# A change to a kernel

A Trainium2 kernel in raw Bass. Each change is traced through the code before it is run; then its result is given, and at the end why.

## The inputs

From the reference program:

~~~python
kernel_name = 'mk_seq_postln_d2_jaxref_r8_98fd07'
~~~

The reference program's inputs, by name, type and shape:

~~~text
L0_attn_hidden_states: float32 [1, 1024, 512]
L0_attn_w_q_down: float32 [512, 192]
L0_attn_w_q_up_nope: float32 [192, 4096]
L0_attn_w_q_up_rope: float32 [192, 2048]
L0_attn_w_kv_down: float32 [512, 64]
L0_attn_w_k_rope: float32 [512, 64]
L0_attn_w_uk: float32 [4096, 64]
L0_attn_w_uv: float32 [4096, 64]
L0_attn_w_out: float32 [4096, 512]
L0_ffn_W: float32 [512, 512]
L0_ffn_b: float32 [512]
L0_ffn_A: float32 [64, 512]
L0_ffn_B: float32 [512, 64]
L0_ffn_gate_w: float32 [4, 512]
L0_ffn_gate_b: float32 [4]
L1_attn_w_qkv: float32 [1536, 512]
L1_attn_q_ln_w: float32 [512]
L1_attn_q_ln_b: float32 [512]
L1_attn_k_ln_w: float32 [512]
L1_attn_k_ln_b: float32 [512]
L1_attn_w_out: float32 [512, 512]
L1_ffn_ln_w: float32 [512]
L1_ffn_gate_w: float32 [1792, 512]
L1_ffn_up_w: float32 [1792, 512]
L1_ffn_down_w: float32 [512, 1792]
~~~

## The kernel

This version passes the check below. Parts that the changes do not touch are left out, as marked.

~~~python
from contextlib import ExitStack
import numpy as np
import concourse.bass as bass
from concourse import mybir
F32 = mybir.dt.float32
F32R = mybir.dt.float32r
BF16 = mybir.dt.bfloat16
ACT = mybir.ActivationFunctionType
ALU = mybir.AluOpType
AX = mybir.AxisListType
P = 128
S = 1024
D = 512
ST = S // P
DK = D // P
# ... lines 16 to 31 left out
    def sb(self, name, shape, dt=F32):
        return self.ctx.enter_context(self.nc.sbuf_tensor(name, shape, dt))
    def ps(self, name, shape, dt=F32):
        return self.ctx.enter_context(self.nc.psum_tensor(name, shape, dt))
    def sem(self, name):
        return self.ctx.enter_context(self.nc.semaphore(name))
# ... lines 38 to 42 left out
        last = pe.matmul(out, l, r, start=start and n == 0, stop=stop and n == len(terms) - 1)
# ... lines 44 to 46 left out
        al = Alloc(nc, ctx)
# ... lines 48 to 55 left out
        tr = [al.ps(f"tr{i}", [P, DK, P]) for i in range(2)]
        pj = [al.ps(f"pj{i}", [P, BANK]) for i in range(4)]
        pc = al.ps("pc", [P, ST, KVL])
        x_in, wd_in = [al.sem(f"a_x_in{n}") for n in range(2)], al.sem("a_wd_in")
# ... lines 60 to 63 left out
        ckv_ps, done = al.sem("a_ckv_ps"), al.sem("a_done")
# ... lines 65 to 67 left out
            def _(sp):
                x = io["x"].rearrange("b (j p) d -> p (b j) d", p=P)
                for n in range(2):
                    sp.dma_start(keep.x[:, 4 * n:4 * n + 4, :], x[:, 4 * n:4 * n + 4, :]).then_inc(x_in[n], 16)
                rope = io["w_k_rope"].rearrange("(k p) n -> p k n", p=P)
                kv = io["w_kv_down"].rearrange("(k p) n -> p k n", p=P)
                sp.dma_start(wd_f[:, :, 0:QL], io["w_q_down"].rearrange("(k p) n -> p k n", p=P)).then_inc(wd_in, 16)
                for n in range(2):
                    at = QL + n * P
                    sp.dma_start(wd_f[:, :, at:at + 64], kv).then_inc(wd_in, 16)
                sp.dma_start(wd_f[:, :, QL + 64:QL + 128], rope).then_inc(wd_in, 16)
                sp.dma_start(wd_f[:, :, QL + 192:QL + 224], rope[:, :, 32:64]).then_inc(wd_in, 16)
                sp.dma_start(wd_f[:, :, QL + 224:QL + 256], rope[:, :, 0:32]).then_inc(wd_in, 16)
                sp.dma_start(keep.cos[:], io["cos"]).then_inc(wd_in, 16)
                sp.dma_start(keep.sin[:], io["sin"]).then_inc(wd_in, 16)
            @block.gpsimd
            def _(pool):
                pool.memset(keep.ident[:], 0.0).then_inc(const_ok, 1)
                pool.memset(keep.ident_b[:], 0.0).then_inc(const_ok, 1)
                pool.memset(keep.mask[:], 0.0).then_inc(const_ok, 1)
                pool.memset(keep.mask_t[:], 0.0).then_inc(const_ok, 1)
                pool.wait_ge(const_ok, 4)
                for m in (keep.ident, keep.ident_b):
                    pool.affine_select(out=m[:], in_=m[:], compare_op=ALU.not_equal, fill=1.0, base=0,
                                       pattern=[[-1, P]], channel_multiplier=1).then_inc(const_ok, 1)
                pool.affine_select(out=keep.mask[:], in_=keep.mask[:], compare_op=ALU.is_ge, fill=NEG, base=0,
                                   pattern=[[-1, P]], channel_multiplier=1).then_inc(const_ok, 1)
                pool.affine_select(out=keep.mask_t[:], in_=keep.mask_t[:], compare_op=ALU.is_ge, fill=NEG, base=0,
                                   pattern=[[1, P]], channel_multiplier=-1).then_inc(const_ok, 1)
# ... lines 97 to 175 left out
def stage_mla(nc, io, keep):
    with ExitStack() as ctx:
        al = Alloc(nc, ctx)
# ... lines 179 to 250 left out
        with nc.Block() as block:
            @block.sync
            def _(sp):
                load_q(sp, 0)
                load_k(sp, 0)
                load_o(sp, 0)
                def pair(p, more):
                    if more:
                        sp.wait_ge(wt_ps, p + 1)
                        sp.wait_ge(wlat_ps, p + 1)
                        sp.wait_ge(wsplit, 4 * p + 4)
                        load_q(sp, p + 1)
                        load_k(sp, p + 1)
                        sp.wait_ge(wo_ps, p + 1)
                        load_o(sp, p + 1)
                pair(0, True)
                with sp.Fori(1, PAIRS - 1) as p:
                    pair(p, True)
# ... lines 269 to 316 left out
                def turn(p, n):
                    pe.wait_ge(pnorm, NS * p + n + 1)
                    for g, (m, j0, nb) in enumerate(groups):
                        if m == n:
                            from_one(pe, pt_ev, NG * p + g - 1)
                            for b in range(nb):
                                last = pe.transpose(tb[g % 2][:, b, :], probs[n % 4][:, (j0 + b) * P:(j0 + b + 1) * P],
                                                    keep.ident[:])
                            last.then_inc(pt_ps, 1)
# ... lines 326 to 511 left out
            def _(pool):
# ... lines 513 to 532 left out
class Norm:
    def __init__(self, al, name, n):
        self.n = n
        self.st, self.mv = al.sb(name + "_st", [P, n, 6]), al.sb(name + "_mv", [P, n, 2])
        self.sd, self.rs = al.sb(name + "_sd", [P, n]), al.sb(name + "_rs", [P, n])
        self.st_ok, self.mv_ok, self.ve_ok, self.sd_ok, self.rs_ok, self.x_ok = (
            al.sem(f"{name}_{s}") for s in ("st", "mv", "ve", "sd", "rs", "x"))
    def stats(self, dve, t, x):
        dve.bn_stats(self.st[:, t, :], x).then_inc(self.st_ok, 1)
        dve.wait_ge(self.st_ok, t + 1)
        dve.bn_aggr(self.mv[:, t, :], self.st[:, t, :]).then_inc(self.mv_ok, 1)
    def variance(self, dve, eps=1e-5):
        dve.wait_ge(self.mv_ok, self.n)
        dve.tensor_scalar(self.sd[:], self.mv[:, :, 1], eps, None, ALU.add).then_inc(self.ve_ok, 1)
    def root(self, act):
        act.wait_ge(self.ve_ok, 1)
        act.activation(self.sd[:], self.sd[:], ACT.Sqrt).then_inc(self.sd_ok, 1)
    def inverse(self, dve):
        dve.wait_ge(self.sd_ok, 1)
        dve.reciprocal(self.rs[:], self.sd[:]).then_inc(self.rs_ok, 1)
        dve.wait_ge(self.rs_ok, 1)
    def apply(self, dve, t, x):
        dve.tensor_scalar(x, x, self.mv[:, t, 0:1], self.rs[:, t:t + 1], ALU.subtract, ALU.mult).then_inc(self.x_ok, 1)
RANKS = (8, 16, 32, 64)
MR = RANKS[-1]
NR = len(RANKS)
CLIP = 8.0
HD1 = 16
SCALE1 = HD1 ** -0.5
def stage_route(nc, io, keep):
    with ExitStack() as ctx:
        al = Alloc(nc, ctx)
        w_f, ag_f, b_f = al.sb("c_w", [P, DK, D]), al.sb("c_ag", [MR + NR, D]), al.sb("c_b", [P, DK, MR])
        bias, gate_b = al.sb("c_bias", [P, D]), al.sb("c_gate_b", [P, NR])
        wT_h, wT_l = al.sb("wT_h", [P, DK, D], F32R), al.sb("wT_l", [P, DK, D], F32R)
        agT_h, agT_l = al.sb("agT_h", [P, DK, MR + NR], F32R), al.sb("agT_l", [P, DK, MR + NR], F32R)
        bT_h, bT_l = al.sb("bT_h", [MR, DK, P], F32R), al.sb("bT_l", [MR, DK, P], F32R)
        xT_h, xT_l = al.sb("x1T_h", [P, DK, S], F32R), al.sb("x1T_l", [P, DK, S], F32R)
        ag = al.sb("ag", [P, ST, MR + NR])
        top, less, gate = al.sb("top", [P, ST]), al.sb("less", [P, ST, NR]), al.sb("gate", [P, ST, NR])
        loT_h, loT_l = al.sb("loT_h", [MR, ST, P], F32R), al.sb("loT_l", [MR, ST, P], F32R)
        tr = [al.ps(f"c_tr{i}", [P, DK, P]) for i in range(2)]
        pag = [al.ps(f"c_ag{i}", [P, 4, MR + NR]) for i in range(2)]
        po = [al.ps(f"c_po{i}", [P, D]) for i in range(4)]
        n1, n2 = Norm(al, "n1", ST), Norm(al, "n2", ST)
        names = "w_in b_in tr_ps tr_h tr_l ag_ps ag_ev route biased out_ps out_ev"
        w_in, b_in, tr_ps, tr_h, tr_l, ag_ps, ag_ev, route, biased, out_ps, out_ev = (
            al.sem("c_" + n) for n in names.split())
        jobs = [([w_f[:, t, k * P:(k + 1) * P] for k in range(DK)], (wT_h, wT_l), slice(t * P, (t + 1) * P)) for t in range(DK)]
        jobs += [([ag_f[:, k * P:(k + 1) * P] for k in range(DK)], (agT_h, agT_l), slice(0, MR + NR))]
        jobs += [([b_f[:, t, :] for t in range(DK)], (bT_h, bT_l), slice(0, P))]
        JX = len(jobs)
# ... lines 585 to 588 left out
        def shape(n):
            src, dst, cols = jobs[n]
            return src[0].shape[0], src[0].shape[1]
        with nc.Block() as block:
            @block.sync
            def _(sp):
                sp.dma_start(w_f[:], io["L0_ffn_W"].rearrange("(t p) n -> p t n", p=P)).then_inc(w_in, 16)
                sp.dma_start(ag_f[0:MR, :], io["L0_ffn_A"]).then_inc(w_in, 16)
                sp.dma_start(ag_f[MR:MR + NR, :], io["L0_ffn_gate_w"]).then_inc(w_in, 16)
# ... lines 598 to 604 stand in the diff
            def _(pe):
                def turn(n):
                    rows, cols = shape(n)
                    if n >= 2:
                        pe.wait_ge(tr_l, n - 1)
                    for b, src in enumerate(jobs[n][0]):
                        last = pe.transpose(tr[n % 2][0:cols, b, 0:rows], src, keep.ident[0:rows, 0:rows])
                    last.then_inc(tr_ps, 1)
# ... lines 613 to 654 left out
            def _(act):
                def split(n):
                    rows, cols = shape(n)
                    act.wait_ge(tr_ps, n + 1)
                    dst = jobs[n][1][0]
                    act.copy(dst[:, :, jobs[n][2]], tr[n % 2][0:cols, :, 0:rows]).then_inc(tr_h, 1)
# ... lines 661 to 672 left out
            def _(dve):
                def split(n):
                    rows, cols = shape(n)
                    dst_h, dst_l = jobs[n][1]
                    dve.wait_ge(tr_h, n + 1)
                    dve.tensor_tensor(dst_l[:, :, jobs[n][2]], tr[n % 2][0:cols, :, 0:rows],
                                      dst_h[:, :, jobs[n][2]].bitcast(F32), ALU.subtract).then_inc(tr_l, 1)
# ... lines 680 to 690 left out
                scores = ag[:, :, MR:MR + NR]
# ... lines 692 to 718 left out
                for j in range(ST):
                    n2.apply(dve, j, keep.x[:, j, :])
            @block.gpsimd
            def _(pool):
                pool.wait_ge(b_in, 32)
                for j in range(ST):
                    pool.wait_ge(tr_ps, JX + j + 1)
                    pool.tensor_tensor(keep.x[:, j, :], keep.x[:, j, :], bias[:], ALU.add).then_inc(biased, 1)
def stage_qkv(nc, io, keep):
    with ExitStack() as ctx:
        al = Alloc(nc, ctx)
        xT_h, xT_l = al.sb("x2T_h", [P, DK, S], F32R), al.sb("x2T_l", [P, DK, S], F32R)
        NW = 3 * D // P
        wT_h, wT_l = al.sb("wqkvT_h", [P, DK, 3 * D], F32R), al.sb("wqkvT_l", [P, DK, 3 * D], F32R)
        tr = [al.ps(f"d_tr{i}", [P, DK, P]) for i in range(2)]
        po = [al.ps(f"d_po{i}", [P, D]) for i in range(4)]
        nq = Norm(al, "nqk", 2 * ST)
        names = "tr_ps tr_h tr_l out_ps clip scaled_q scaled_k done"
        tr_ps, tr_h, tr_l, out_ps, clip, scaled_q, scaled_k, done = (al.sem("d_" + n) for n in names.split())
        jobs = [([keep.x[:, j, k * P:(k + 1) * P] for k in range(DK)], xT_h, xT_l, slice(j * P, (j + 1) * P)) for j in range(ST)]
        jobs += [([keep.wqkv[:, t, k * P:(k + 1) * P] for k in range(DK)], wT_h, wT_l, slice(t * P, (t + 1) * P)) for t in range(NW)]
# ... lines 740 to 745 stand in the diff
                for n, (src, h, l, cols) in enumerate(jobs):
                    if n >= 2:
                        pe.wait_ge(tr_l, n - 1)
                    for k in range(DK):
                        last = pe.transpose(tr[n % 2][:, k, :], src[k], keep.ident[:])
                    last.then_inc(tr_ps, 1)
# ... lines 752 to 763 left out
            def _(act):
                for n, (src, h, l, cols) in enumerate(jobs):
                    act.wait_ge(tr_ps, n + 1)
                    act.copy(h[:, :, cols], tr[n % 2][:]).then_inc(tr_h, 1)
                nq.root(act)
            @block.vector
            def _(dve):
                for n, (src, h, l, cols) in enumerate(jobs):
                    dve.wait_ge(tr_h, n + 1)
                    dve.tensor_tensor(l[:, :, cols], tr[n % 2][:], h[:, :, cols].bitcast(F32), ALU.subtract).then_inc(tr_l, 1)
                for n, (j, c) in enumerate(order):
                    dve.wait_ge(out_ps, n + 1)
                    dve.tensor_scalar(dest[c][:, j, :], po[n % 4][:], CLIP, -CLIP, ALU.min, ALU.max).then_inc(clip, 1)
# ... lines 777 to 803 stand in the diff
HG = 4
GROUPS = H1 // HG
EX = 16
# ... lines 807 to 822 left out
def m_step(n):
    return n % HG, ST - 1 - n // HG
def chunk_cols(c):
    j, half = CHUNKS[c]
# ... lines 827 to 833 stand in the diff
                order.append(("m", m))
                m_cols += (m_step(m)[1] + 1) * P
# ... lines 836 to 838 left out
        if c >= 1:
            order.append(("pv", c - 1))
    order += [("m", n) for n in range(m, M_STEPS if with_m else 0)]
    return order + [("pv", len(CHUNKS) - 1)]
# ... lines 843 to 849 stand in the diff
        RING = 3
        probs = [al.sb(f"l1_probs{i}", [P, HG, BANK]) for i in range(RING)]
# ... lines 852 to 856 left out
        sm = [al.ps(f"l1_sm{i}", [P, S]) for i in range(2)]
        SLOTS = 3
# ... lines 859 to 867 stand in the diff
        ROWS = 16 * 2 * HG
        first_half = 4
# ... lines 870 to 879 left out
        with nc.Block() as block:
            @block.sync
            def _(sp):
                def load(g):
                    for dst, src in ((qx, "alibi_q"), (kx, "alibi_k")):
                        sp.dma_start(dst[:, :, :, 0:EX].bitcast(F32), io[src][g]).then_inc(x_in, 16)
                def maxima(g, u, first=False):
                    sp.wait_ge(tr_free, 1 if first else 2 * g)
                    for h in range(HG):
                        for c in range(2):
                            src = (2 * h + c) * ST
                            sp.dma_start(qT[u][64 * (h % 2) + c:64 * (h % 2) + c + 1, h // 2, :].bitcast(F32),
                                         mT[src:src + ST, :].bitcast(F32)).then_inc(rows_in, 16)
                def phase(g, u, more):
                    maxima(g + 1, 1 - u)
# ... lines 895 to 901 stand in the diff
                sp.wait_ge(t_ps, 8)
                load(2)
# ... lines 904 to 909 left out
            def _(pe):
                def build(g, u, first=False):
                    pe.wait_ge(x_in, 32 * g + 32)
                    pe.wait_ge(built, BUILT * g + BUILT)
                    for b, dsts in enumerate(((sm[0], sm[1]), (turn_k, turn_q))):
# ... lines 915 to 920 stand in the diff
                                                    keep.ident[:])
                            last.then_inc(t_ps, 1)
                def m(g, u, n):
                    h, i = m_step(n)
                    if n < 2:
                        pe.wait_ge(kT_ok, 4 * g + 4)
# ... lines 927 to 972 left out
                def phase(g, u, with_m, with_build):
                    for kind, n in alibi_order(with_m):
# ... lines 975 to 977 left out
                            e(g, u, n)
                        else:
# ... lines 980 to 990 stand in the diff
                    m(0, 0, n)
                maxima(0)
                pe.wait_ge(maxed, M_STEPS)
# ... lines 994 to 996 left out
            def _(act):
# ... lines 998 to 1005 left out
                def phase(g, u, with_m, with_build):
                    for n in range(E_STEPS):
                        c, h = n // HG, n % HG
                        act.wait_ge(sE, E_STEPS * g + n + 1)
                        if h == 0 and c >= RING:
                            act.wait_ge(pv_ps, NC * g + c - RING + 1)
                        w = chunk_cols(c)[1]
                        act.activation(probs[c % RING][:, h, 0:w], banks[:, n % SLOTS, 0:w], ACT.Exp).then_inc(exped, 1)
                        if c == first_half + 1 and h == 0:
                            out(g, 0)
# ... lines 1016 to 1023 stand in the diff
            def _(dve):
                def turned(g, u):
                    for h, src in enumerate((sm[0], sm[0], turn_k)):
                        dve.wait_ge(t_ps, 4 * g + 2 * (h // 2) + 1)
                        dve.tensor_copy(kT[u][rows(h), h, :], src[rows(h), :]).then_inc(kT_ok, 1)
# ... lines 1029 to 1060 left out
                dve.tensor_copy(qx[:, :, :, 16:32], cols(keep.q, 0)).then_inc(built, 1)
                for j in (slice(4, 8), slice(0, 4)):
                    dve.tensor_copy(kx[:, j, :, 16:32], cols(keep.k, 0, j)).then_inc(built, 1)
                dve.wait_ge(built, 2)
                dve.tensor_tensor(qx[:, :, :, 48:64], cols(keep.q, 0), qx[:, :, :, 32:48].bitcast(F32),
# ... lines 1066 to 1075 stand in the diff
            @block.gpsimd
            def _(pool):
                def group(g, u):
                    pool.tensor_copy(qx[:, :, :, 32:48], cols(keep.q, g)).then_inc(built, 1)
                    pool.tensor_copy(kx[:, :, :, 48:64], cols(keep.k, g)).then_inc(built, 1)
                    pool.tensor_copy(qx[:, :, :, 16:32], cols(keep.q, g)).then_inc(built, 1)
                    pool.wait_ge(built, BUILT * g + 2)
                    for j in (slice(4, 8), slice(0, 4)):
                        pool.tensor_copy(kx[:, j, :, 16:32], cols(keep.k, g, j)).then_inc(built, 1)
                    pool.tensor_tensor(qx[:, :, :, 48:64], cols(keep.q, g), qx[:, :, :, 32:48].bitcast(F32),
                                       ALU.subtract).then_inc(built, 1)
                    pool.tensor_tensor(kx[:, :, :, 32:48], cols(keep.k, g), kx[:, :, :, 48:64].bitcast(F32),
# ... lines 1088 to 1095 stand in the diff
                    pool.wait_ge(ones, 2 * u + 1)
                    pool.memset(vx[u][:, :, :, HD1:HD1 + 1], 1.0).then_inc(ones, 1)
                    pool.wait_ge(ones, 2 * u + 2)
                    values(u, u)
                pool.wait_ge(t_ps, 4)
                group(1, 1)
                with pool.Fori(1, GROUPS // 2) as i:
                    for u in range(2):
                        g = i * 2 + u
                        pool.wait_ge(t_ps, 4 * g)
                        group(g, u)
                        pool.wait_ge(pv_ps, NC * (g - 1))
# ... lines 1108 to 1153 stand in the diff
                        if n >= 2:
                            pe.wait_ge(tr_l, n - 1)
                        for k, src in enumerate(jobs[n][0]):
                            last = pe.transpose(tr[n % 2][:, k, :], src, keep.ident[:])
                        last.then_inc(tr_ps, 1)
# ... lines 1159 to 1171 stand in the diff
                        pe.wait_ge(tr_l, DK + j + 1)
                        if j >= 4:
                            pe.wait_ge(out_ev, j - 3)
                        rows = slice(j * P, (j + 1) * P)
                        terms = []
                        for k in range(DK):
# ... lines 1178 to 1186 stand in the diff
                def _(act):
# ... lines 1188 to 1203 stand in the diff
                    def split(n):
# ... lines 1205 to 1250 stand in the diff
        a_l = [al.sb(f"a_l{i}", [P, BANK], F32R) for i in range(2)]
        pg, pu = ([al.ps(f"h_{n}{i}", [P, BANK]) for i in range(2)] for n in "gu")
        pd = [al.ps(f"h_d{i}", [P, D]) for i in range(4)]
        STEPS = 2 * IT
        with nc.Block() as block:
            def each(eng, step):
                for half in range(2):
                    base = half * IT
                    for t in range(2):
                        step(half, base + t, t, t)
                    with eng.Fori(1, IT // 2 - 1) as i:
                        for u in range(2):
# ... lines 1263 to 1270 stand in the diff
            def _(pe):
                def down_part(n, u, first, last):
                    pe.wait_ge(dh, n + 1)
                    pe.wait_ge(dl, n + 1)
# ... lines 1275 to 1299 left out
                    down_part(n - 1, 1 - u, before == 0, before == -1)
                each(pe, step)
                down_part(STEPS - 1, 1, False, True)
# ... lines 1303 to 1312 stand in the diff
                            act.wait_ge(gu, 2 * n)
                        upper_gu(n + 1, t + 1, 1 - u)
# ... lines 1315 to 1326 left out
                each(act, step)
                n4.root(act)
# ... lines 1329 to 1340 stand in the diff
                        lower_d(n + 1, t + 1, 1 - u)
                lower_gu(0, 0, 0)
                lower_d(0, 0, 0)
                each(pool, step)
            @block.vector
            def _(dve):
# ... lines 1347 to 1375 left out
def program(nc, io, out, upto=9):
    with ExitStack() as ctx:
        al = Alloc(nc, ctx)
        keep = Kept()
        keep.x = al.sb("x_tok", [P, ST, D])
        keep.ident, keep.ident_b = al.sb("ident", [P, P]), al.sb("ident_b", [P, P], BF16)
        keep.mask, keep.mask_t = al.sb("mask", [P, P], BF16), al.sb("mask_t", [P, P], BF16)
        with ExitStack() as layer0:
# ... lines 1384 to 1389 left out
            stage_latent(nc, io, keep)
            if upto >= 1:
# ... lines 1392 to 1404 stand in the diff
                    if upto >= 3:
                        stage_qkv(nc, io, keep)
# ... lines 1407 to 1410 left out
        with ExitStack() as last:
            stored = Alloc(nc, last).sem("stored")
            with nc.Block() as block:
                @block.sync
                def _(sp):
                    sp.dma_start(out.rearrange("b (j p) d -> p (b j) d", p=P), keep.x[:]).then_inc(stored, 16)
                    sp.wait_ge(stored, 16)
# ... lines 1418 to 1429 left out
def kernel(**inputs):
# ... lines 1431 to 1434 left out
    io = {n: nc.dram_tensor(f"in_{n}", a.shape, mybir.dt.from_np(a.dtype), kind="ExternalInput").ap()
# ... lines 1436 to 1440 left out
~~~

## The check

Each version is built for the chip and then run in the instruction-level simulator with its race detector on. The run must end, and the outputs must be finite and agree with the reference within bounds. A version can fail by a data race, a semaphore race, a deadlock, NaN or inf, wrong values, a read of memory that it has not written, or a refusal by the build. The simulator fills memory that was never written with NaN and refuses most reads of bytes that still belong to an earlier tile.

## Change 1, to the kernel above

~~~diff
--- before.py
+++ after.py
@@ -598,7 +598,7 @@
                 sp.dma_start(b_f[:], io["L0_ffn_B"].rearrange("(t p) n -> p t n", p=P)).then_inc(w_in, 16)
                 sp.dma_start(bias[:], io["L0_ffn_b"].partition_broadcast(P)).then_inc(b_in, 16)
                 sp.dma_start(gate_b[:], io["L0_ffn_gate_b"].partition_broadcast(P)).then_inc(b_in, 16)
-                sp.dma_start(keep.wqkv[:], io["L1_attn_w_qkv"].rearrange("(t p) n -> p t n", p=P)).then_inc(keep.wqkv_in, 16)
+                sp.dma_start(keep.wqkv, io["L1_attn_w_qkv"].rearrange("(t p) n -> p t n", p=P)).then_inc(keep.wqkv_in, 16)
                 for n, name in enumerate(("q_ln_w", "q_ln_b", "k_ln_w", "k_ln_b")):
                     sp.dma_start(keep.qk_ln[:, n, :], io["L1_attn_" + name].partition_broadcast(P)).then_inc(keep.ln_in, 16)
             @block.tensor
@@ -740,6 +740,10 @@
         order = [(j, c) for c in range(2) for j in range(ST)] + [(j, 2) for j in range(ST)]
         dest = (keep.q, keep.k, keep.v)
         with nc.Block() as block:
+            @block.sync
+            def _(sp):
+                for dst, src in ((keep.qx, "alibi_q"), (keep.kx, "alibi_k")):
+                    sp.dma_start(dst[:, :, :, 0:EX].bitcast(F32), io[src][0]).then_inc(keep.alibi_in, 16)
             @block.tensor
             def _(pe):
                 pe.wait_ge(keep.wqkv_in, 16)
@@ -777,27 +781,26 @@
                     if c < 2:
                         dve.wait_ge(clip, n + 1)
                         nq.stats(dve, n, dest[c][:, j, :])
-                    if n == 2 * ST:
+                    if n == 2 * ST - 1:
                         nq.variance(dve)
-                nq.inverse(dve)
-                dve.wait_ge(keep.ln_in, 64)
-                for t in list(range(ST, 2 * ST)) + list(range(ST)):
-                    nq.apply(dve, t, dest[t // ST][:, t % ST, :])
-                for j in range(ST):
-                    dve.wait_ge(nq.x_ok, ST + j + 1)
-                    dve.scalar_tensor_tensor(out=keep.q[:, j, :], in0=keep.q[:, j, :], scalar=SCALE1,
-                                             in1=keep.qk_ln[:, 0, :], op0=ALU.mult, op1=ALU.mult).then_inc(scaled_q, 1)
-                for j in range(ST):
-                    dve.wait_ge(scaled_q, j + 1)
-                    dve.scalar_tensor_tensor(out=keep.q[:, j, :], in0=keep.qk_ln[:, 1, :], scalar=SCALE1,
-                                             in1=keep.q[:, j, :], op0=ALU.mult, op1=ALU.add).then_inc(done, 1)
+                    if c == 2:
+                        if j == 0:
+                            nq.inverse(dve)
+                            dve.wait_ge(keep.ln_in, 64)
+                        nq.apply(dve, ST + j, keep.k[:, j, :])
+                        nq.apply(dve, j, keep.q[:, j, :])
+                        dve.wait_ge(nq.x_ok, 2 * j + 2)
+                        dve.scalar_tensor_tensor(out=keep.q[:, j, :], in0=keep.q[:, j, :], scalar=SCALE1,
+                                                 in1=keep.qk_ln[:, 0, :], op0=ALU.mult, op1=ALU.mult).then_inc(scaled_q, 1)
+                        dve.wait_ge(scaled_q, j + 1)
+                        dve.scalar_tensor_tensor(out=keep.q[:, j, :], in0=keep.qk_ln[:, 1, :], scalar=SCALE1,
+                                                 in1=keep.q[:, j, :], op0=ALU.mult, op1=ALU.add).then_inc(done, 1)
             @block.gpsimd
             def _(pool):
                 pool.wait_ge(keep.ln_in, 64)
                 for j in range(ST):
-                    pool.wait_ge(nq.x_ok, j + 1)
+                    pool.wait_ge(nq.x_ok, 2 * j + 1)
                     pool.tensor_tensor(keep.k[:, j, :], keep.k[:, j, :], keep.qk_ln[:, 2, :], ALU.mult).then_inc(scaled_k, 1)
-                for j in range(ST):
                     pool.wait_ge(scaled_k, j + 1)
                     pool.tensor_tensor(keep.k[:, j, :], keep.k[:, j, :], keep.qk_ln[:, 3, :], ALU.add).then_inc(done, 1)
 H1 = 32
@@ -827,7 +830,7 @@
     first = max(j * P, half * BANK)
     return first, (half + 1) * BANK - first
 def alibi_order(with_m):
-    order, m, m_cols, e_cols = [], 0, -3 * S, 0
+    order, m, m_cols, e_cols = [], 0, 0, 0
     for c in range(len(CHUNKS)):
         for h in range(HG):
             while with_m and m < M_STEPS and m_cols <= e_cols:
@@ -843,7 +846,7 @@
 def stage_alibi(nc, io, keep):
     with ExitStack() as ctx:
         al = Alloc(nc, ctx)
-        qx, kx = al.sb("qx", [P, ST, HG, 64], F32R), al.sb("kx", [P, ST, HG, 64], F32R)
+        qx, kx, x_in = keep.qx, keep.kx, keep.alibi_in
         qT = [al.sb(f"qT{u}", [P, 2, S], F32R) for u in range(2)]
         kT = [al.sb(f"kT{u}", [P, HG, S], F32R) for u in range(2)]
         vx = [al.sb(f"vx{u}", [P, ST, HG, 32]) for u in range(2)]
@@ -859,9 +862,9 @@
         banks = al.ps("l1_banks", [P, SLOTS + 1, BANK])
         pv = banks[:, SLOTS, :]
         turn_k, turn_q = (banks[:, 2 * n:2 * n + 2, :].rearrange("p b c -> p (b c)") for n in range(2))
-        names = ("x_in ones zeros built vx_ok t_ps qT_ok kT_ok scores maxed nmaxh split rows_ps rows_in sE exped pv_ps oT_ok "
+        names = ("ones zeros zeros0 built vx_ok t_ps qT_ok kT_ok scores maxed nmaxh split rows_ps rows_in sE exped pv_ps oT_ok "
                  "back recip tr_free")
-        (x_in, ones, zeros, built, vx_ok, t_ps, qT_ok, kT_ok, scores, maxed, nmaxh_ok, split, rows_ps, rows_in, sE, exped, pv_ps,
+        (ones, zeros, zeros0, built, vx_ok, t_ps, qT_ok, kT_ok, scores, maxed, nmaxh_ok, split, rows_ps, rows_in, sE, exped, pv_ps,
          oT_ok, back_ps, recip, tr_free) = (al.sem("e_" + n) for n in names.split())
         NC, LAST = len(CHUNKS), GROUPS - 1
         BUILT = 7
@@ -895,7 +898,7 @@
                     if more:
                         sp.wait_ge(t_ps, 4 * g + 12)
                         load(g + 3)
-                load(0)
+                prefetch_gated(sp, io, keep)
                 sp.wait_ge(t_ps, 4)
                 load(1)
                 maxima(0, 0, first=True)
@@ -915,6 +918,8 @@
                         for src, dst in zip((kx, qx), dsts):
                             if dst is turn_k and not first:
                                 pe.wait_ge(tr_free, 2 * g - 2 if not (isinstance(g, int) and g == 1) else 1)
+                            if dst is turn_q and not first and not (isinstance(g, int) and g == 1):
+                                pe.wait_ge(oT_ok, 2 * g - 2)
                             for j in range(ST):
                                 last = pe.transpose(dst[:, j * P:(j + 1) * P],
                                                     src[:, j, 2 * b:2 * b + 2, :].rearrange("p h c -> p (h c)").bitcast(F32),
@@ -980,11 +985,12 @@
                             values(g, u, n)
                     if with_m:
                         maxima(g + 1)
-                    pe.wait_ge(oT_ok, 2 * g + 2)
                     if with_build:
                         pe.wait_ge(maxed, M_STEPS * (g + 2))
                         build(g + 2, u)
                         pe.wait_ge(qT_ok, 2 * g + 6)
+                    else:
+                        pe.wait_ge(oT_ok, 2 * g + 2)
                     back(g)
                 build(0, 0, first=True)
                 for n in range(M_STEPS):
@@ -1016,8 +1022,9 @@
                     out(g, 1)
                     if with_build:
                         turned(g + 2, u)
-                act.wait_ge(zeros, 3)
+                act.wait_ge(zeros0, 1)
                 turned(0, 0)
+                act.wait_ge(zeros, 2)
                 turned(1, 1)
                 phases(act, phase)
             @block.vector
@@ -1066,10 +1073,12 @@
                                   ALU.subtract).then_inc(built, 1)
                 dve.tensor_tensor(kx[:, :, :, 32:48], cols(keep.k, 0), kx[:, :, :, 48:64].bitcast(F32),
                                   ALU.subtract).then_inc(built, 1)
-                dve.wait_ge(zeros, 3)
+                dve.memset(kT[0][:].bitcast(F32), 0.0).then_inc(zeros0, 1)
+                dve.wait_ge(zeros0, 1)
                 turned(0, 0)
                 for n in range(M_STEPS):
                     m(0, n)
+                dve.wait_ge(zeros, 2)
                 maxima(0, first=True)
                 turned(1, 1)
                 phases(dve, phase)
@@ -1088,8 +1097,7 @@
                                        ALU.subtract).then_inc(built, 1)
                 def values(g, u):
                     pool.tensor_copy(vx[u][:, :, :, 0:HD1], cols(keep.v, g)).then_inc(vx_ok, 1)
-                for u in range(2):
-                    pool.memset(kT[u][:].bitcast(F32), 0.0).then_inc(zeros, 1)
+                pool.memset(kT[1][:].bitcast(F32), 0.0).then_inc(zeros, 1)
                 pool.memset(nmax_hl[:], 0.0).then_inc(zeros, 1)
                 for u in range(2):
                     pool.memset(vx[u][:], 0.0).then_inc(ones, 1)
@@ -1108,46 +1116,58 @@
                         values(g, u)
 IM = 1792
 IT = IM // P
+EARLY = (0, 1, IT - 1)
+def gated_weight(keep, t, c):
+    if isinstance(t, int):
+        return keep.gated_early[:, EARLY.index(t), c, :] if t in EARLY else keep.gated_late[:, t - 2, c, :]
+    return keep.gated_late[:, bass.ds(t - 2, 1), c, :].rearrange("p o c -> p (o c)")
+def gated_load(t):
+    return 0 if t in EARLY else min(t // 2, (IT - len(EARLY)) // 2)
+def load_gated(sp, io, keep, t):
+    r = slice(t * P, (t + 1) * P)
+    sp.dma_start(gated_weight(keep, t, 0), io["L1_ffn_gate_w"][r, :]).then_inc(keep.gated_in[gated_load(t)], 16)
+    sp.dma_start(gated_weight(keep, t, 1), io["L1_ffn_up_w"][r, :]).then_inc(keep.gated_in[gated_load(t)], 16)
+    sp.dma_start(gated_weight(keep, t, 2).rearrange("p (k c) -> p k c", k=DK),
+                 io["L1_ffn_down_w"][:, r].rearrange("(k p) c -> p k c", p=P)).then_inc(keep.gated_in[gated_load(t)], 16)
+def prefetch_gated(sp, io, keep):
+    sp.dma_start(keep.wo_f[:], io["L1_attn_w_out"].rearrange("(t p) n -> p t n", p=P)).then_inc(keep.wo_in, 16)
+    for t in EARLY:
+        load_gated(sp, io, keep, t)
 def stage_gated(nc, io, keep, upto=9):
     with ExitStack() as ctx:
         al = Alloc(nc, ctx)
         xT_h, xT_l = al.sb("x3T_h", [P, DK, S], F32R), al.sb("x3T_l", [P, DK, S], F32R)
-        RING = 3
-        gT, uT, dT = (al.sb(n, [P, IT, D]) for n in ("gT", "uT", "dT"))
+        keep.gated_late = al.sb("gated_late", [P, IT - len(EARLY), 3, D])
         lnw = al.sb("lnw", [P, D])
-        ms, m2 = al.sb("ms", [P, ST]), al.sb("m2", [P, ST])
-        n3, n4 = Norm(al, "n3", ST), Norm(al, "n4", ST)
-        nr = Norm(al, "nr", ST)
-        names = "wo_in ln_in w_in tr_ps tr_h tr_l wt_ps wt_act wt_dve out_ps out_ev nx ms"
-        wo_in, ln_in, w_in, tr_ps, tr_h, tr_l, wt_ps, wt_act, wt_dve, out_ps, out_ev, nx, ms_ok = (
-            al.sem("g_" + n) for n in names.split())
-        w_ins = [al.sem(f"g_w_in{i}") for i in range(RING)]
-        tr_src = keep.attn
+        HT = ST // 2
+        n3 = [Norm(al, f"n3{half}", HT) for half in "ab"]
+        rms, rms_inv = ([al.sb(f"{n}{half}", [P, HT]) for half in "ab"] for n in ("rms", "rms_inv"))
+        n4 = Norm(al, "n4", ST)
+        names = "ln_in tr_ps tr_h tr_l wt_ps out_ps out_ev nx"
+        ln_in, tr_ps, tr_h, tr_l, wt_ps, out_ps, out_ev, nx = (al.sem("g_" + n) for n in names.split())
+        wt_read = [al.sem(f"g_wt_read{i}") for i in range(2)]
+        ms_ok, root_ok, rinv_ok = (al.sem("g_" + n) for n in ("ms", "root", "rinv"))
         with ExitStack() as c1:
             a1 = Alloc(nc, c1)
-            wo_f = a1.sb("wo_f", [P, DK, D])
             woT_h, woT_l = a1.sb("woT_h", [P, DK, D], F32R), a1.sb("woT_l", [P, DK, D], F32R)
-            stage = a1.sb("w_stage", [P, RING, 3, D])
             tr = [a1.ps(f"g_tr{i}", [P, DK, P]) for i in range(4)]
             po = [a1.ps(f"g_po{i}", [P, D]) for i in range(4)]
-            jobs = [([wo_f[:, t, k * P:(k + 1) * P] for k in range(DK)], woT_h, woT_l, slice(t * P, (t + 1) * P)) for t in range(DK)]
+            jobs = [([keep.wo_f[:, t, k * P:(k + 1) * P] for k in range(DK)], woT_h, woT_l, slice(t * P, (t + 1) * P))
+                    for t in range(DK)]
             jobs += [([keep.attn[:, j, k * P:(k + 1) * P] for k in range(DK)], xT_h, xT_l, slice(j * P, (j + 1) * P)) for j in range(ST)]
             JX = len(jobs)
             jobs += [([keep.attn[:, j, k * P:(k + 1) * P] for k in range(DK)], xT_h, xT_l, slice(j * P, (j + 1) * P)) for j in range(ST)]
-            wjobs = [(t, c) for t in range(IT) for c in range(3)]
+            wjobs = [(t, c) for t in list(EARLY) + [t for t in range(IT) if t not in EARLY] for c in range(3)]
+            BESIDE = 3 * ST
+            def weight_dst(m):
+                return gated_weight(keep, *wjobs[m])
             with nc.Block() as block:
                 @block.sync
                 def _(sp):
-                    sp.dma_start(wo_f[:], io["L1_attn_w_out"].rearrange("(t p) n -> p t n", p=P)).then_inc(wo_in, 16)
                     sp.dma_start(lnw[:], io["L1_ffn_ln_w"].partition_broadcast(P)).then_inc(ln_in, 16)
                     for t in range(IT):
-                        if t >= RING:
-                            sp.wait_ge(wt_ps, 3 * (t - RING) + 3)
-                        r = slice(t * P, (t + 1) * P)
-                        sp.dma_start(stage[:, t % RING, 0, :], io["L1_ffn_gate_w"][r, :]).then_inc(w_ins[t % RING], 16)
-                        sp.dma_start(stage[:, t % RING, 1, :], io["L1_ffn_up_w"][r, :]).then_inc(w_ins[t % RING], 16)
-                        sp.dma_start(stage[:, t % RING, 2, :].rearrange("p (k c) -> p k c", k=DK),
-                                     io["L1_ffn_down_w"][:, r].rearrange("(k p) c -> p k c", p=P)).then_inc(w_ins[t % RING], 16)
+                        if t not in EARLY:
+                            load_gated(sp, io, keep, t)
                 @block.tensor
                 def _(pe):
                     def turn(n):
@@ -1159,13 +1179,14 @@
                     def turn_weight(m):
                         t, c = wjobs[m]
                         if c == 0:
-                            pe.wait_ge(w_ins[t % RING], 48 * (t // RING + 1))
+                            load = gated_load(t)
+                            pe.wait_ge(keep.gated_in[load], 48 * sum(gated_load(x) == load for x in range(IT)))
                         if m >= 2:
-                            pe.wait_ge((wt_act, wt_dve)[m % 2], m // 2)
+                            pe.wait_ge(wt_read[m % 2], m // 2)
                         for k in range(DK):
-                            last = pe.transpose(tr[2 + m % 2][:, k, :], stage[:, t % RING, c, k * P:(k + 1) * P], keep.ident[:])
+                            last = pe.transpose(tr[2 + m % 2][:, k, :], gated_weight(keep, t, c)[:, k * P:(k + 1) * P], keep.ident[:])
                         last.then_inc(wt_ps, 1)
-                    pe.wait_ge(wo_in, 16)
+                    pe.wait_ge(keep.wo_in, 16)
                     for n in range(JX):
                         turn(n)
                     for j in range(ST):
@@ -1178,9 +1199,14 @@
                             terms += [(xT_h[:, k, rows], woT_h[:, k, :]), (xT_l[:, k, rows], woT_h[:, k, :]),
                                       (xT_h[:, k, rows], woT_l[:, k, :])]
                         three(pe, po[j % 4][:], terms).then_inc(out_ps, 1)
-                    for m in range(len(wjobs)):
+                        for m in range(3 * j, 3 * j + 3):
+                            turn_weight(m)
+                    for j in range(HT):
+                        pe.wait_ge(nx, j + 1)
+                        turn(JX + j)
+                    for m in range(BESIDE, len(wjobs)):
                         turn_weight(m)
-                    for j in range(ST):
+                    for j in range(HT, ST):
                         pe.wait_ge(nx, j + 1)
                         turn(JX + j)
                 @block.scalar
@@ -1188,16 +1214,28 @@
                     def split(n):
                         act.wait_ge(tr_ps, n + 1)
                         act.copy(jobs[n][1][:, :, jobs[n][3]], tr[n % 2][:]).then_inc(tr_h, 1)
+                    def weight(m):
+                        act.wait_ge(wt_ps, m + 1)
+                        act.copy(weight_dst(m), tr[2 + m % 2][:].rearrange("p k c -> p (k c)")).then_inc(wt_read[m % 2], 1)
+                    def rms_root(half):
+                        act.wait_ge(ms_ok, 3 * half + 3)
+                        act.activation(rms[half][:], rms[half][:], ACT.Sqrt).then_inc(root_ok, 1)
                     for n in range(JX):
                         split(n)
-                    for m in range(0, len(wjobs), 2):
-                        t, c = wjobs[m]
-                        act.wait_ge(wt_ps, m + 1)
-                        act.copy((gT, uT, dT)[c][:, t, :], tr[2][:].rearrange("p k c -> p (k c)")).then_inc(wt_act, 1)
-                        if m == 20:
-                            n3.root(act)
-                    nr.root(act)
-                    for n in range(JX, len(jobs)):
+                    for m in range(0, BESIDE, 2):
+                        weight(m)
+                        if m == 12:
+                            n3[0].root(act)
+                        if m == 16:
+                            rms_root(0)
+                    n3[1].root(act)
+                    for n in range(JX, JX + HT):
+                        split(n)
+                    for m in range(BESIDE, len(wjobs)):
+                        weight(m)
+                        if m == BESIDE + 8:
+                            rms_root(1)
+                    for n in range(JX + HT, len(jobs)):
                         split(n)
                 @block.vector
                 def _(dve):
@@ -1205,46 +1243,59 @@
                         dve.wait_ge(tr_h, n + 1)
                         h, l, cols = jobs[n][1:]
                         dve.tensor_tensor(l[:, :, cols], tr[n % 2][:], h[:, :, cols].bitcast(F32), ALU.subtract).then_inc(tr_l, 1)
+                    def project(j):
+                        dve.wait_ge(out_ps, j + 1)
+                        dve.tensor_tensor(keep.x[:, j, :], po[j % 4][:], keep.x[:, j, :], ALU.add).then_inc(out_ev, 1)
+                        dve.wait_ge(out_ev, j + 1)
+                        n3[j // HT].stats(dve, j % HT, keep.x[:, j, :])
+                    def weight(m):
+                        dve.wait_ge(wt_ps, m + 1)
+                        dve.tensor_copy(weight_dst(m), tr[2 + m % 2][:].rearrange("p k c -> p (k c)")).then_inc(wt_read[m % 2], 1)
+                    def norm(half):
+                        n3[half].inverse(dve)
+                        for t in range(HT):
+                            n3[half].apply(dve, t, keep.x[:, HT * half + t, :])
+                        var, rs = n3[half].mv[:, :, 1], n3[half].rs[:]
+                        dve.tensor_tensor(rms[half][:], var, rs, ALU.mult).then_inc(ms_ok, 1)
+                        dve.wait_ge(ms_ok, 3 * half + 1)
+                        dve.tensor_tensor(rms[half][:], rms[half][:], rs, ALU.mult).then_inc(ms_ok, 1)
+                        dve.wait_ge(ms_ok, 3 * half + 2)
+                        dve.tensor_scalar(rms[half][:], rms[half][:], 1e-5, None, ALU.add).then_inc(ms_ok, 1)
+                    def scale(half):
+                        dve.wait_ge(root_ok, half + 1)
+                        dve.reciprocal(rms_inv[half][:], rms[half][:]).then_inc(rinv_ok, 1)
+                        dve.wait_ge(rinv_ok, half + 1)
+                        dve.wait_ge(n3[half].x_ok, HT)
+                        dve.wait_ge(ln_in, 16)
+                        for t in range(HT):
+                            j = HT * half + t
+                            dve.scalar_tensor_tensor(out=keep.attn[:, j, :], in0=keep.x[:, j, :], scalar=rms_inv[half][:, t:t + 1],
+                                                     in1=lnw[:], op0=ALU.mult, op1=ALU.mult).then_inc(nx, 1)
                     for n in range(JX):
                         split(n)
                     for j in range(ST):
-                        dve.wait_ge(out_ps, j + 1)
-                        dve.tensor_tensor(keep.x[:, j, :], po[j % 4][:], keep.x[:, j, :], ALU.add).then_inc(out_ev, 1)
-                        dve.wait_ge(out_ev, j + 1)
-                        n3.stats(dve, j, keep.x[:, j, :])
-                    n3.variance(dve)
-                    def weight(m):
-                        t, c = wjobs[m]
-                        dve.wait_ge(wt_ps, m + 1)
-                        dve.tensor_copy((gT, uT, dT)[c][:, t, :], tr[3][:].rearrange("p k c -> p (k c)")).then_inc(wt_dve, 1)
-                    for m in range(1, 26, 2):
-                        weight(m)
-                    n3.inverse(dve)
-                    for j in range(ST):
-                        n3.apply(dve, j, keep.x[:, j, :])
-                    for j in range(ST):
-                        dve.wait_ge(n3.x_ok, j + 1)
-                        nr.stats(dve, j, keep.x[:, j, :])
-                    dve.wait_ge(nr.mv_ok, ST)
-                    dve.tensor_tensor(m2[:], nr.mv[:, :, 0], nr.mv[:, :, 0], ALU.mult).then_inc(ms_ok, 1)
-                    dve.wait_ge(ms_ok, 1)
-                    dve.scalar_tensor_tensor(out=nr.sd[:], in0=nr.mv[:, :, 1], scalar=1e-5, in1=m2[:], op0=ALU.add,
-                                             op1=ALU.add).then_inc(nr.ve_ok, 1)
-                    for m in range(27, len(wjobs), 2):
-                        weight(m)
-                    nr.inverse(dve)
-                    dve.wait_ge(ln_in, 16)
-                    for j in range(ST):
-                        dve.scalar_tensor_tensor(out=keep.attn[:, j, :], in0=keep.x[:, j, :], scalar=nr.rs[:, j:j + 1],
-                                                 in1=lnw[:], op0=ALU.mult, op1=ALU.mult).then_inc(nx, 1)
-                    for n in range(JX, len(jobs)):
+                        project(j)
+                        if j == HT - 1:
+                            n3[0].variance(dve)
+                        for m in range(3 * j, 3 * j + 3):
+                            if m % 2 == 1:
+                                weight(m)
+                        if j == HT:
+                            norm(0)
+                        if j == HT + 1:
+                            scale(0)
+                    n3[1].variance(dve)
+                    for n in range(JX, JX + HT):
+                        split(n)
+                    norm(1)
+                    scale(1)
+                    for n in range(JX + HT, len(jobs)):
                         split(n)
         if upto == 3:
             return
         names = "guh gul dh dl gu ex den rec sil a_f a_h a_l down fin"
         guh, gul, dh, dl, gu, ex_ok, den_ok, rec_ok, sil_ok, af_ok, ah_ok, al_ok, down, fin = (al.sem("h_" + n) for n in names.split())
-        w_h = [[al.sb(f"{n}_h{i}", [P, D], F32R) for n in "gud"] for i in range(2)]
-        w_l = [[al.sb(f"{n}_l{i}", [P, D], F32R) for n in "gud"] for i in range(2)]
+        w_h, w_l = ([[al.sb(f"{n}_{part}{i}", [P, D], F32R) for n in "gud"] for i in range(2)] for part in "hl")
         ex, den = al.sb("ex", [P, BANK]), al.sb("den", [P, BANK])
         act_f = al.sb("act_f", [P, BANK])
         a_h = [al.sb(f"a_h{i}", [P, BANK], F32R) for i in range(2)]
@@ -1263,8 +1314,8 @@
                             step(half, i * 2 + (base + u), i * 2 + u, u)
                     for t in range(IT - 2, IT):
                         step(half, base + t, t, t % 2)
-            def tile(w, t):
-                return w[:, t % IT, :] if isinstance(t, int) else w[:, bass.ds(t, 1), :].rearrange("p o c -> p (o c)")
+            def tile(t, c):
+                return gated_weight(keep, t % IT if isinstance(t, int) else t, c)
             def last_step(n):
                 return isinstance(n, int) and n == STEPS - 1
             @block.tensor
@@ -1303,10 +1354,10 @@
             @block.scalar
             def _(act):
                 def upper_gu(n, t, u):
-                    for c, w in enumerate((gT, uT)):
-                        act.copy(w_h[u][c][:], tile(w, t)).then_inc(guh, 1)
+                    for c in range(2):
+                        act.copy(w_h[u][c][:], tile(t, c)).then_inc(guh, 1)
                 def upper_d(n, t, u):
-                    act.copy(w_h[u][2][:], tile(dT, t)).then_inc(dh, 1)
+                    act.copy(w_h[u][2][:], tile(t, 2)).then_inc(dh, 1)
                 def step(half, n, t, u):
                     if not last_step(n):
                         if not (isinstance(n, int) and n == 0):
@@ -1329,12 +1380,12 @@
             @block.gpsimd
             def _(pool):
                 def lower_gu(n, t, u):
-                    for c, w in enumerate((gT, uT)):
+                    for c in range(2):
                         pool.wait_ge(guh, 2 * n + c + 1)
-                        pool.tensor_tensor(w_l[u][c][:], tile(w, t), w_h[u][c][:].bitcast(F32), ALU.subtract).then_inc(gul, 1)
+                        pool.tensor_tensor(w_l[u][c][:], tile(t, c), w_h[u][c][:].bitcast(F32), ALU.subtract).then_inc(gul, 1)
                 def lower_d(n, t, u):
                     pool.wait_ge(dh, n + 1)
-                    pool.tensor_tensor(w_l[u][2][:], tile(dT, t), w_h[u][2][:].bitcast(F32), ALU.subtract).then_inc(dl, 1)
+                    pool.tensor_tensor(w_l[u][2][:], tile(t, 2), w_h[u][2][:].bitcast(F32), ALU.subtract).then_inc(dl, 1)
                 def step(half, n, t, u):
                     if not last_step(n):
                         lower_gu(n + 1, t + 1, 1 - u)
@@ -1392,13 +1443,20 @@
                 stage_mla(nc, io, keep)
         with ExitStack() as layer1:
             a1 = Alloc(nc, layer1)
-            keep.attn = a1.sb("attn", [P, ST, D])
+            keep.q = a1.sb("l1_q", [P, ST, D])
+            keep.gated_early = a1.sb("gated_early", [P, D // P, 3, D])
+            keep.wqkv = keep.gated_early[:].rearrange("p t c d -> p (t c) d")
+            keep.gated_in = [a1.sem(f"gated_in{i}") for i in range(1 + (IT - len(EARLY)) // 2)]
+            keep.wo_f, keep.wo_in = a1.sb("wo_f", [P, DK, D]), a1.sem("l1_wo_in")
+            keep.attn = keep.q
             with ExitStack() as heads:
                 a2 = Alloc(nc, heads)
-                keep.q, keep.k, keep.v = (a2.sb("l1_" + n, [P, ST, D]) for n in "qkv")
+                keep.k, keep.v = (a2.sb("l1_" + n, [P, ST, D]) for n in "kv")
+                keep.qx, keep.kx = (a2.sb(n, [P, ST, HG, 64], F32R) for n in ("qx", "kx"))
+                keep.alibi_in = a2.sem("alibi_in")
                 with ExitStack() as proj:
                     a3 = Alloc(nc, proj)
-                    keep.wqkv, keep.qk_ln = a3.sb("wqkv", [P, 3 * D // P, D]), a3.sb("qk_ln", [P, 4, D])
+                    keep.qk_ln = a3.sb("qk_ln", [P, 4, D])
                     keep.wqkv_in, keep.ln_in = a3.sem("wqkv_in"), a3.sem("ln_in")
                     if upto >= 2:
                         stage_route(nc, io, keep)
~~~

### Trace

1. Hunks in order.
- Route: the `keep.wqkv` DMA takes an AP instead of a tensor.
- stage_qkv: a sync program loads alibi group 0 into `keep.qx/kx` on `keep.alibi_in`. The q/k norm is folded into the c==2 trips, with new counts on `nq.x_ok`.
- `alibi_order`: `m_cols` starts at 0.
- stage_alibi: `qx, kx, x_in` come from keep, `zeros0` is new, `load(0)` becomes `prefetch_gated`, and the `oT_ok` wait moves. DVE clears `kT[0]`, and `zeros` counts to 2.
- stage_gated: weights are loaded in place into `gated_early`/`gated_late` and transposed onto themselves. `n3` is halved, the RMS formula is new, and waits use `wt_read`.
- Gated loop: `tile(t, c)`.
- Program: `keep.attn = keep.q`; `wo_f`, `gated_early`, `gated_in`, `wo_in`, `qx`, `kx` and `alibi_in` live longer.

2. The wqkv view. `gated_early` is [P, 4, 3, 512], and "p t c d -> p (t c) d" gives 12 rows of 512, which is 3*D//P = 12. Indexing `[:, t, k*P:...]` works on an AP. `prefetch_gated` overwrites these bytes only in the alibi Block, after stage_qkv's Block and its PE transposes have ended.

3. The qkv norm. Does variance at n==15 come too early? `nq.stats(dve, 15, ...)` stands just before it, and variance waits `mv_ok` 16, reached by n=0..15. At n=16 `inverse` waits `sd_ok`. The Act root follows only its own splits, which do not depend on outputs, so no cycle forms. `x_ok` runs k0=1, q0=2, k1=3, q1=4, ..., k7=15, q7=16. Pool waits 2j+1 for k_j and DVE waits 2j+2 for q_j. These match, and DVE is the only incrementer. `scaled_q` j+1 and `scaled_k` j+1 also match.

4. Alibi group 0 load. It fills columns 0:16 with +32. PE still does `pe.wait_ge(x_in, 32 * g + 32)`, so build(0) waits 32. load(1) follows t_ps 4, hence after the first 32. `BUILT` writers touch 16:64 only, disjoint from the DMA.

5. The zeros split. DVE memsets `kT[0]`, waits `zeros0`, then runs turned(0,0). Act waits `zeros0` before its own turned(0,0). Pool raises `zeros` twice (`kT[1]`, `nmax_hl`). Both DVE and Act wait for 2 before turned(1,1), and DVE waits for it before `maxima(0, first=True)`. Could m(0,n) touch `nmax_hl` before that wait? The body of m is left out. The name and the placement point to maxima, but this is not closed by a printed line.

6. The moved `oT_ok` wait. In phase g, build(g+2) now writes sm[0], sm[1] and turn_k before it. turn_q covers banks 2 and 3, and bank 3 is `pv`. The new wait is 2(g+2)-2 = 2g+2, the same number as before, and precedes the first turn_q transpose. build(1) is exempt and runs before any out. Build(2) in phase 0 waits 2, which is out(0,0) and out(0,1). Banks 0 and 1 held scores read by exp; the last pv needs those exps, so PE has passed them. sm is behind `pe.wait_ge(maxed, M_STEPS * (g + 2))`, and turn_k has its `tr_free` wait. back(g) reads oT after build's wait, or after the else branch. Act does out(g,1) before turned(g+2), so `oT_ok` does not depend on the turn. The increment sites of `tr_free` are left out.

7. `alibi_order`. Only the interleaving moves; every m is still issued before the last pv, and e/pv order among themselves stays. The DVE consumes m in n order. Its phase body is not printed, but the softmax drain visible on Act waits for `sE` and `pv_ps`, not for a semaphore that m raises.

8. `attn` aliasing `q`. Attention output of group g needs E scores of g, which need build(g), which waits for `built`, incremented after the reads of q's columns g. Output columns for g are presumably the same head columns, so the later groups' q remains intact; the storing line is left out.

9. Gated loads. IT=14, 6 semaphores. Load 0: t=0,1,13, 144. Load 1: 2,3, 96. Loads 2 to 4 likewise 96. Load 5: 10,11,12, since min(6,5)=5, 144. The wait is always 48 times the count, the whole total, so the shared-semaphore hazard in the Trainium skill's DMA page (two DMAs in flight filling each other's count) does not arise. Late slots: t-2 for 2..12 gives 0..10 of 11.

10. In-place transposes. `weight_dst(m)` is written after `wt_ps` m+1, raised by the last of four transposes of that same row; PE matmuls complete in order. PSUM tr[2+m%2]: PE at m waits `wt_read[m%2]` m//2. For m=23, 11 odd jobs on DVE. For m=25, 12, still all DVE. For m=27, 13, where the thirteenth is Act's m=25, itself behind PE's wait for 12. So no mix can satisfy a wait early.

11. The gated schedule. j=3: variance(0). j=4: PE issues 12..14, Act does 12 then root(0), DVE does 13 then norm(0). j=5: DVE does 15 and 17; PE 17 needs DVE's 15. Act does 14, 16, then rms_root(0) on `ms_ok` 3. scale(0) waits `root_ok` 1 and raises nx to 4. j=6,7: DVE does 19, 21, 23 and Act 18, 20, 22. Then variance(1) meets root(1). PE turns 12..15 (nx 1..4), Act and DVE split them, and PE goes on to weights 24..41, which only Act drains. DVE norm(1) raises `ms_ok` to 6; Act after m=32 does rms_root(1); scale(1) gives nx 8. No cycle.

12. Data in that schedule. scale(0) overwrites attn rows 0..3 after all first transposes were split. xT is rewritten only after `tr_ps` of jobs that PE issued behind all projections. The RMS: after LayerNorm without affine the mean square is var*rs*rs, plus 1e-5, then root and reciprocal. The old form's squared mean is about zero.

13. Gated loop indices. Prologue t+1 = 1, 2 are ints (early, late 0). Fori i=1..5 gives t+1 = 3..12, late 1..10. The tail t+1=13 is early 2, and 14%14=0 is early 0. No register index reaches an early tile.

14. Space in bytes at the gated loop: x and q 32768, constants 1280, early 24576, wo_f 8192, xT 32768, late 67584, lnw 2048, norms and rms 704, w_h/w_l 24576, ex/den/act_f 6144, a_h/a_l 8192. Sum 208832 against 212992, so it fits. stage_qkv: 66816 + k, v 32768 + qx, kx 16384 + qk_ln 8192 + xT 32768 + wT 49152 + norm 640 = 206720, fits. Alibi grows by 16 KiB: printed parts come to 113.25 + 16 + 32 + 8 + 24 = 193.25 KiB, leaving about 14.75 KiB for mT, nmax and output tiles on lines left out. That total cannot be formed.

15. Weighing. The riskiest new access is the early turn_q transpose over the pv bank, closed by `pe.wait_ge(oT_ok, 2 * g - 2)`; the in-place weight writes are closed by `wt_ps`. Among what remains open are the alibi space and the hidden use of `nmax_hl` and `tr_free`. No printed line leads to a failure, so a pass is forecast.

Verdict before the run: it passes the check (chance of passing: 77 in 100).

### Result

The version passed the check.

## Why change 1 passed

A near version was refused by the build:

~~~text
AssertionError: ran out of SBUF while allocating tensor wqkvT_l (dt.float32r[128, 4, 1536]); need 24576B, have 12896B (base=216448, top=229344)
  line 1493, in kernel: program(nc, io, out)
  line 1461, in program: stage_qkv(nc, io, keep)
  line 733, in stage_qkv: wT_h, wT_l = al.sb("wqkvT_h", [P, DK, 3 * D], F32R), al.sb("wqkvT_l", [P, DK, 3 * D], F32R)
  line 33, in sb: return self.ctx.enter_context(self.nc.sbuf_tensor(name, shape, dt))
~~~

From that version to this one (the hunks that bear on the fault; 7 others are left out):

~~~diff
--- before.py
+++ after.py
@@ -594,11 +593,11 @@
             @block.sync
             def _(sp):
-                sp.dma_start(w_f, io["L0_ffn_W"].rearrange("(t p) n -> p t n", p=P)).then_inc(w_in, 16)
+                sp.dma_start(w_f[:], io["L0_ffn_W"].rearrange("(t p) n -> p t n", p=P)).then_inc(w_in, 16)
                 sp.dma_start(ag_f[0:MR, :], io["L0_ffn_A"]).then_inc(w_in, 16)
                 sp.dma_start(ag_f[MR:MR + NR, :], io["L0_ffn_gate_w"]).then_inc(w_in, 16)
                 sp.dma_start(b_f[:], io["L0_ffn_B"].rearrange("(t p) n -> p t n", p=P)).then_inc(w_in, 16)
-                sp.dma_start(bias, io["L0_ffn_b"].partition_broadcast(P)).then_inc(b_in, 16)
+                sp.dma_start(bias[:], io["L0_ffn_b"].partition_broadcast(P)).then_inc(b_in, 16)
                 sp.dma_start(gate_b[:], io["L0_ffn_gate_b"].partition_broadcast(P)).then_inc(b_in, 16)
-                sp.dma_start(keep.wqkv[:], io["L1_attn_w_qkv"].rearrange("(t p) n -> p t n", p=P)).then_inc(keep.wqkv_in, 16)
+                sp.dma_start(keep.wqkv, io["L1_attn_w_qkv"].rearrange("(t p) n -> p t n", p=P)).then_inc(keep.wqkv_in, 16)
                 for n, name in enumerate(("q_ln_w", "q_ln_b", "k_ln_w", "k_ln_b")):
                     sp.dma_start(keep.qk_ln[:, n, :], io["L1_attn_" + name].partition_broadcast(P)).then_inc(keep.ln_in, 16)
@@ -1443,6 +1445,7 @@
             a1 = Alloc(nc, layer1)
             keep.q = a1.sb("l1_q", [P, ST, D])
-            keep.gated_early = a1.sb("gated_early", [P, len(EARLY), 3, D])
-            keep.gated_in = [a1.sem(f"gated_in{t}") for t in range(IT)]
+            keep.gated_early = a1.sb("gated_early", [P, D // P, 3, D])
+            keep.wqkv = keep.gated_early[:].rearrange("p t c d -> p (t c) d")
+            keep.gated_in = [a1.sem(f"gated_in{i}") for i in range(1 + (IT - len(EARLY)) // 2)]
             keep.wo_f, keep.wo_in = a1.sb("wo_f", [P, DK, D]), a1.sem("l1_wo_in")
             keep.attn = keep.q
@@ -1454,5 +1457,5 @@
                 with ExitStack() as proj:
                     a3 = Alloc(nc, proj)
-                    keep.wqkv, keep.qk_ln = a3.sb("wqkv", [P, 3 * D // P, D]), a3.sb("qk_ln", [P, 4, D])
+                    keep.qk_ln = a3.sb("qk_ln", [P, 4, D])
                     keep.wqkv_in, keep.ln_in = a3.sem("wqkv_in"), a3.sem("ln_in")
                     if upto >= 2:
~~~

The tightest risk that a run shows is SBUF space in `stage_qkv`. The near version was refused at `wqkvT_l`: it needed 24576 B and had 12896, with base 216448 and top 229344.

That version held `gated_early` as `[P, len(EARLY), 3, D]`, 18432 B, and a separate `wqkv` of 24576 B: 43008 B together. The passing version makes one buffer of `[P, D // P, 3, D]`, 24576 B, and sets `keep.wqkv = keep.gated_early[:].rearrange("p t c d -> p (t c) d")`. That saves 18432 B. The base at the same allocation becomes 198016, `wqkvT_l` ends at 222592, and 6752 B remain for 640 B of Norm tiles. The deciding rule is the allocator's limit, from the message.

Sharing the bytes is safe because `stage_qkv` transposes `keep.wqkv` in its own Block, while `prefetch_gated(sp, io, keep)` refills them in the later alibi Block. The other reuse, weights written over their own source, is held by `act.wait_ge(wt_ps, m + 1)` and `dve.wait_ge(wt_ps, m + 1)`: the increment sits on the last transpose of that row. No run removed those waits.

On a chip. No chip run of this version is shown, and a pass in the simulator leaves that open.

The trace in hindsight. The forecast was right. Steps 2 and 14 decided it: the view's lifetime and the 206720 B total for `stage_qkv`, which recounts correctly.

Step 1 is loose in "takes an AP instead of a tensor": the old argument `keep.wqkv[:]` was already an AP, and what changed is that `keep.wqkv` itself is now a view. Nothing in the forecast rests on it.

Step 14 is false in "against 212992". The near version's printed allocations before `wqkvT_l` total 199936 B, yet its base is 216448, so 16512 B precede them; with top 229344, the room is 212832 B. Both full sums still fit.

Steps 5, 6, 7, 8 and part of 14 leaned on left-out lines or a guess. The pass settles for this check the alibi space and the doubts over `nmax_hl`, `tr_free` and the output columns that share bytes with `keep.q`.

To carry over. When a prefetch makes buffers live through an earlier stage, add up that stage's SBUF in bytes. Where a buffer is shared to make room, check that its last compute reader's Block ends, or that a wait covers that reader, before the refill is issued.
